# A change to a kernel

A Trainium2 kernel in raw Bass. Each change is traced through the code before it is run; then its result is given, and at the end why.

## The inputs

From the reference program:

~~~python
kernel_name = 'mk_conv_preact_d4_conv_nchw384_r4_98ae3f'
~~~

The reference program's inputs, by name, type and shape:

~~~text
x: float32 [16, 96, 16, 16]
L0_conv_row_a_logit: float32 [16]
L0_conv_row_U: float32 [16, 8]
L0_conv_row_V: float32 [16, 8]
L0_conv_row_Win: float32 [16, 96]
L0_conv_row_bin: float32 [16]
L0_conv_row_Wg: float32 [16, 96]
L0_conv_row_bg: float32 [16]
L0_conv_row_Wout: float32 [96, 16]
L0_conv_row_bout: float32 [96]
L0_conv_row_Wskip: float32 [96, 96]
L0_conv_row_bskip: float32 [96]
L0_conv_col_a_logit: float32 [16]
L0_conv_col_U: float32 [16, 8]
L0_conv_col_V: float32 [16, 8]
L0_conv_col_Win: float32 [16, 96]
L0_conv_col_bin: float32 [16]
L0_conv_col_Wg: float32 [16, 96]
L0_conv_col_bg: float32 [16]
L0_conv_col_Wout: float32 [96, 16]
L0_conv_col_bout: float32 [96]
L0_conv_col_Wskip: float32 [96, 96]
L0_conv_col_bskip: float32 [96]
L0_conv_g1_w: float32 [16, 96]
L0_conv_g1_b: float32 [16]
L0_conv_g2_w: float32 [96, 16]
L0_conv_g2_b: float32 [96]
L0_conv_norm_w: float32 [96]
L0_conv_norm_b: float32 [96]
L1_conv_conv_w: float32 [96, 192]
L1_conv_conv_b: float32 [96]
L1_conv_bn_gamma: float32 [96]
L1_conv_bn_beta: float32 [96]
L1_conv_bn_mean: float32 [96]
L1_conv_bn_var: float32 [96]
L2_conv_weight_coord: float32 [1, 4, 2]
L2_conv_radius: float32 [1, 4, 1, 1]
L2_conv_weights: float32 [1, 96, 4]
L3_conv_fft_filter: float32 [96, 8, 5]
L3_conv_w_in: float32 [96, 96]
L3_conv_w_dw: float32 [96, 1, 3, 3]
L3_conv_w_out: float32 [96, 48]
~~~

## The kernel

This version passes the check below. Parts that the changes do not touch are left out, as marked.

~~~python
import numpy as np
import concourse.bass as bass
from concourse import mybir
from contextlib import ExitStack
B, C, H, W = 16, 96, 16, 16
S, R, GR = 16, 8, 16
NP = 2
PAIRS = B // NP
PIX = H * W
N = NP * PIX
HALF = PIX // 2
LN = H * NP
K2, PAD2, NPT = 11, 5, 4
P8 = 8
NF = P8 * (P8 // 2 + 1)
HID2 = C // 2
MID = 64
CP = MID + HID2
WP = W + 2
HP = H + 1
ROWS = NP * HP - 1
WIN = 3 * P8
BIG = 1e30
GN_EPS, LN_EPS, BN_EPS = 1e-5, 1e-6, 1e-5
STEPS = PAIRS + 5
XW_DVE, XW_POOL = (0, 1), (2, 3)
FILL = 6
def active(step):
    return tuple(age <= step < PAIRS + age for age in range(6))
def gn_range(step):
    on = [b for b, age in ((1, 1), (2, 2), (3, 4)) if age <= step < PAIRS + age]
# ... lines 32 to 43 stand in the diff
    return cols, at
def shape_constants():
    c = {}
    c["group"] = np.kron(np.eye(32), np.ones((3, 3))) / 6.0
    c["ones"] = np.full((C, C), 1.0 / C)
    c["halfid"] = 0.5 * np.eye(C)
    c["id32"] = np.eye(32)
    c["ident"] = np.eye(128)
    c["mhalf"] = np.full((128, 16), -0.5)
    c["mone"] = np.full((128, 16), -1.0)
    yl, xi = np.divmod(np.arange(128), W)
    xo, q = np.arange(W), np.arange(-P8, 2 * P8)
    dx, dy = xi[:, None] - xo[None], yl[:, None] - q[None]
    c["dx"], c["dy"] = dx / PAD2, dy / PAD2
    c["bigx"] = np.where(np.abs(dx) <= PAD2, 0.0, BIG)
    c["oney"] = np.where(np.abs(dy) <= PAD2, 1.0, 1.0 - BIG)
    y, x = np.mgrid[0:P8, 0:P8]
    basis, expand = [], []
    for kx in range(P8 // 2 + 1):
        for ky in range(P8):
            own = np.zeros(NF)
            if kx in (0, P8 // 2):
                if ky > P8 // 2:
                    continue
                own[ky * 5 + kx] += 0.5
                own[(P8 - ky) % P8 * 5 + kx] += 0.5
            else:
                own[ky * 5 + kx] = 1.0
            angle = 2 * np.pi * (ky * y + kx * x) / P8
            if kx in (0, P8 // 2) and ky in (0, P8 // 2):
                basis.append(np.cos(angle) / P8)
                expand.append(own)
            else:
                basis += [np.sqrt(2) / P8 * np.cos(angle), np.sqrt(2) / P8 * np.sin(angle)]
                expand += [own, own]
    basis = np.array(basis)
    dft = np.zeros((P8, 2, P8, 2, 64))
    for b in range(2):
        dft[:, b, :, b, :] = basis.transpose(1, 2, 0)
    c["dft"] = dft.reshape(128, 128)
    c["idft"] = c["dft"].T
    c["expand"] = np.tile(np.array(expand).T, (1, 2))
    return c
def build(nc, x, wts, out):
    F32 = mybir.dt.float32
    ALU = mybir.AluOpType
    ACT = mybir.ActivationFunctionType
    AX = mybir.AxisListType
    cols, NW = weight_layout()
    ctx = ExitStack()
    with ctx:
        def sb(name, shape):
            return ctx.enter_context(nc.sbuf_tensor(name, shape, F32))
        def sem(name):
            return ctx.enter_context(nc.semaphore(name))
        wt = sb("weights", [128, NW])
        def w(name, p0=0, p1=128):
            at, n = cols[name]
            return wt[p0:p1, at:at + n]
        x0, x1, x2, x3 = (sb(f"x{i}", [C, N]) for i in range(4))
        x2_late, x3_late, x3_later = (sb(n, [C, N]) for n in ("x2_late", "x3_late", "x3_later"))
# ... lines 105 to 111 stand in the diff
        squares = sb("squares", [C, 4, NP, 2])
        moments = sb("moments", [C, 2, 4, NP])
        msq = sb("msq", [C, 4, NP])
        gvar = sb("gvar", [C, 4, NP])
        rstd = sb("rstd", [C, 4, NP])
        neg_mean, shift = sb("neg_mean", [C, 4, NP]), sb("shift", [C, 4, NP])
        v0sq = sb("v0sq", [C, N])
        tanh_g, u_half = sb("tanh_g", [32, N]), sb("u_half", [32, N])
        ln_msq, ln_var, ln_rstd = (sb(n, [128, 2 * NP]) for n in ("ln_msq", "ln_var", "ln_rstd"))
        gu_col = sb("gu_col", [32, N])
        gu_row = sb("gu_row", [32, N])
        seq = sb("seq", [128, 2, 2, LN])
# ... lines 124 to 132 stand in the diff
        xw = sb("xw", [128, NPT, 2, NP, C])
        y_pix = sb("y_pix", [128, 2, NP, C])
        t_pix = sb("t_pix", [128, 2 * NP, C])
        filt = sb("filt_spec", [128, C])
        spec = sb("spec", [128, 2 * NP, CP])
# ... lines 138 to 148 stand in the diff
        lines = sb("lines", [128, 2, 2, 256])
        toep = sb("toep", [128, 2, 2, 256])
        rinv, nrinv = sb("rinv", [128, NPT]), sb("nrinv", [128, NPT])
        axd, ax = sb("axd", [128, NPT, W]), sb("ax", [128, NPT, W])
        ayd, ay = sb("ayd", [128, NPT, WIN]), sb("ay", [128, NPT, WIN])
        axa, aya = sb("axa", [128, NPT, W]), sb("aya", [128, NPT, WIN])
        graw = sb("graw", [128, NPT, WIN, W])
        bank = [ctx.enter_context(nc.psum_tensor(f"bank{i}", [128, 512], F32)) for i in range(8)]
        p_gn, p_spec = bank[0], bank[0]
        p_proj = bank[1]
        p_ln, p_toep = bank[2], bank[2]
        p_h, p_ssq = p_ln[:, 0:2 * NP * (GR + 1)].rearrange("p (a b) -> p a b", a=2 * NP), p_ln[:, 128:128 + 2 * NP]
        p_l1, p_h1, p_gate = bank[3], bank[3], bank[3]
        p_conv, p_xt = bank[4], bank[4]
        p_d = bank[5]
        p_t, p_inv = bank[6], bank[6]
        p_back, p_out = bank[7], bank[7]
        names = """weights_in x_loaded gn0_stats gn0_sq gn0_e2 gn0_group gn0_moments gn0_msq gn0_var gn0_neg gn0_rstd
        gn0_shift gn_stats gn_sq gn_e2 gn_group gn_moments gn_msq gn_var gn_neg gn_rstd gn_shift
        v0_ready v1_ready v2_ready v3_ready
        proj_done v0sq_done ssq_done proj_read gu_done gu_row_done seq_loaded toep_done hs_read hs_loaded hs_ready
        ln_msq_done ln_var_done ln_rstd_done h_scaled_done h_in_done h1_pix_done h1_back_done h1_done gate_done
        tanh_gate_done d_from_v_done d_done d_read gated_done x0v0_done x1_done
        vert1_done vert2_done horiz_done max_done l1_done gelu1_done x2_done x2_late_done
        xt_done x_pix_done xw_done xw_pool_done conv2_done y_pix_done back_done x3_done x3_late_done x3_later_done
        t_done t_pix_done spec_done spec_ready inv_done tpad_done taps_ab_done two_taps_done tap_done
        gelu3_done prod3_done out_done x_out_done stored
        setup_pe setup_dve setup_act setup_pool powers_done strip_done gn1_done setup_steps lines_loaded toep_ready""".split()
# ... lines 177 to 189 left out
        def _(sp):
            sp.dma_start(wt[:, :], wts).then_inc(s["weights_in"], 16)
            sp.dma_start(x0[:, :], x[:, 0:N]).then_inc(s["x_loaded"], 16)
# ... lines 193 to 199 left out
            def step(k, first):
# ... lines 201 to 203 left out
                if l0 and first + 1 < PAIRS:
                    x_next = value((k + 1) * N)
                if l3b:
                    done3, stored_at = value(k - 4), value((k - 5) * N)
                if l0:
# ... lines 209 to 215 left out
                    if first + 1 < PAIRS:
                        sp.wait_ge(s["x0v0_done"], now)
                        sp.dma_start(x0[:, :], x[:, bass.ds(x_next, N)]).then_inc(s["x_loaded"], 16)
# ... lines 219 to 221 left out
                    back = v_hs[C + S:128, :].rearrange("s (i b n) -> s i b n", i=NP, b=8)
# ... lines 223 to 225 left out
                if l3b:
                    sp.wait_ge(s["x_out_done"], done3)
                    sp.dma_start(out[:, bass.ds(stored_at, N)], x_out[:, :]).then_inc(s["stored"], 16)
# ... lines 229 to 236 left out
        def _(pe):
            mm = nc.tensor.matmul
            pe.wait_ge(s["weights_in"], 16)
            def gn_product(a, b, event, p_gn=p_gn):
                n = (b - a) * NP * 2
                mm(p_gn[0:C, 0:n], w("group", 0, C),
                   stats[:, a:b, :, :].rearrange("p a i (f t) -> p (a i f) t", f=2)[:, :, 1], start=True, stop=True)
                mm(p_gn[0:C, n:2 * n], w("group", 0, C), halves[:, a:b, :, :].rearrange("p a i f -> p (a i f)"),
                   start=True, stop=True).then_inc(s[event], 1)
            mm(bank[0][0:32, 0:32], w("vt", 0, 16), w("ut", 0, 16), start=True, stop=True).then_inc(s["setup_pe"], 1)
            mm(bank[1][0:32, 0:32], w("ut", 0, 16), w("vt", 0, 16), start=True, stop=True).then_inc(s["setup_pe"], 1)
            for r, k in enumerate((1, 2, 4, 8)):
                n = min(k, 15 - k)
                pe.wait_ge(s["powers_done"], 2 * (r + 1))
                mm(bank[0][0:32, 0:n * 32], pw_b[:, k - 1, :], pw_a[:, 0:n, :], start=True, stop=True
                   ).then_inc(s["setup_pe"], 1)
                if k < 8:
                    mm(bank[1][0:32, 0:k * 32], pw_a[:, k - 1, :], pw_b[:, 0:k, :], start=True, stop=True
                       ).then_inc(s["setup_pe"], 1)
                if k == 1:
                    mm(bank[4][:, 0:C], w("expand", 0, NF), w("filt", 0, NF), start=True, stop=True)
                    mm(bank[3][:, 0:GR], w("nb", 0, C).broadcast_to([C, 128]), w("g1", 0, C), start=True, stop=True)
                    pe.wait_ge(s["gn1_done"], 1)
                    mm(bank[2][0:C, 0:GR], w("ones", 0, C), gn1[:, :], start=True, stop=True).then_inc(s["setup_pe"], 1)
                if k == 2:
                    pe.wait_ge(s["gn0_e2"], 1)
                    gn_product(0, 1, "gn0_group", bank[5])
            pe.wait_ge(s["setup_dve"], 1)
            pe.wait_ge(s["setup_pool"], 1)
            def first_norm_means(k):
                after(pe, "gn_moments", k - 1)
                after(pe, "spec_ready", k - 4)
                pe.wait_ge(s["gn0_e2"], k + 1)
                gn_product(0, 1, "gn0_group")
            def change0_from_states(k):
# ... lines 272 to 283 stand in the diff
            def mean_squares(k):
                j = k
                pe.wait_ge(s["v0sq_done"], j + 1)
                for c in range(2 * NP):
                    last = mm(p_ssq[:, c:c + 1], v0sq[:, c * HALF:(c + 1) * HALF], w("ones", 0, C)[:, 0:1],
                              start=True, stop=True)
                last.then_inc(s["ssq_done"], 1)
            def transpose_convolved(k):
                j = k - 3
                after(pe, "x3_done", j)
                after(pe, "x_out_done", j - 2)
                pe.wait_ge(s["y_pix_done"], j + 1)
                for i in range(NP):
                    for co in range(2):
                        at = i * PIX + co * HALF
                        last = nc.tensor.transpose(p_back[0:C, at:at + HALF], y_pix[:, co, i, :], w("ident"))
                last.then_inc(s["back_done"], 1)
            def norm_means(k, gn):
                after(pe, "spec_ready", k - 4)
                after(pe, "gn0_moments", k + 1)
                pe.wait_ge(s["gn_e2"], k)
                gn_product(*gn, "gn_group")
            def transpose_v2(k):
                after(pe, "v2_ready", k - 1)
                after(pe, "y_pix_done", k - 2)
                for ci in range(2):
                    for i in range(NP):
                        at = i * PIX + ci * HALF
                        o = (ci * NP + i) * C
                        last = nc.tensor.transpose(p_xt[:, o:o + C], v2[:, at:at + HALF], w("ident", 0, C)[:, 0:C])
                last.then_inc(s["xt_done"], 1)
            def mix_channels3(k):
                j = k - 4
                pe.wait_ge(s["v3_ready"], j + 1)
                after(pe, "tpad_done", j)
                for c in range(2 * NP):
                    last = mm(p_t[:, c * C:(c + 1) * C], v3[:, c * HALF:(c + 1) * HALF], w("win3", 0, C),
                              start=True, stop=True)
                last.then_inc(s["t_done"], 1)
            def scan(k):
                j = k
                if isinstance(k, int) and k == 0:
                    pe.wait_ge(s["toep_ready"], 1)
                pe.wait_ge(s["seq_loaded"], 32 * (j + 1))
                pe.wait_ge(s["h_scaled_done"], j + 1)
                for m in range(2):
                    for mo in range(2):
                        for ci in range(2):
                            lhs = toep[:, m, ci, mo * 128:(mo + 1) * 128]
                            if m == 0:
                                dst = p_toep[:, mo * LN:(mo + 1) * LN]
                            else:
                                dst = p_toep[:, 2 * LN:4 * LN].rearrange("p (i a w) -> p a i w", i=NP, a=2)[:, mo]
                            last = mm(dst, lhs, seq[:, m, ci, :], start=ci == 0, stop=ci == 1)
                last.then_inc(s["toep_done"], 1)
            def output_product3(k):
# ... lines 340 to 354 stand in the diff
                pe.wait_ge(s["gn_moments"], k)
                mm(p_spec[:, 0:2 * NP * C], w("dft"), t_pix[:, :, :].rearrange("p a b -> p (a b)"),
                   start=True, stop=True).then_inc(s["spec_done"], 1)
            def transpose_h1(k):
                j = k
                pe.wait_ge(s["h1_pix_done"], j + 1)
                after(pe, "gelu1_done", k - 1)
                for c in range(2 * NP):
                    last = nc.tensor.transpose(p_h1[0:GR, c * HALF:(c + 1) * HALF], h1_pix[:, c, :], w("ident"))
                last.then_inc(s["h1_back_done"], 1)
# ... lines 365 to 371 stand in the diff
                for c in range(2 * NP):
                    last = mm(p_inv[0:CP, c * HALF:(c + 1) * HALF], spec[:, c, :], w("idft"), start=True, stop=True)
                last.then_inc(s["inv_done"], 1)
            def convolve_first_halves(k):
                j = k - 3
                pe.wait_ge(s["xw_done"], j + 1)
                pe.wait_ge(s["xw_pool_done"], j + 1)
                convolution(0)
            def convolve_second_halves(k):
                convolution(1).then_inc(s["conv2_done"], 1)
            def change0_from_v(k):
# ... lines 383 to 389 stand in the diff
                if l0 and first > 0:
                    first_norm_means(k)
                if l1:
                    change0_from_states(k - 1)
                if l2b:
                    convolve_first_halves(k)
                if l0:
                    project(k)
                if gn:
                    norm_means(k, gn)
                if l0:
                    mean_squares(k)
                if l2b:
                    convolve_second_halves(k)
                if l2a:
                    transpose_v2(k)
                if l3a:
                    mix_channels3(k)
                if l0:
                    transpose_h1(k)
                if l2b:
                    transpose_convolved(k)
                if l0:
                    scan(k)
                    gate_product(k)
                if l3a:
                    to_spectrum(k)
                if l0:
                    change0_from_v(k)
# ... lines 419 to 449 left out
            def convolution(co):
                for i, (n, ci) in enumerate([(n, ci) for n in range(NPT) for ci in range(2)]):
                    q = P8 * (1 + co - ci)
                    last = mm(p_conv[:, co * NP * C:(co + 1) * NP * C],
# ... lines 454 to 464 left out
        def _(act):
            f = nc.scalar.activation
            act.wait_ge(s["weights_in"], 16)
            f(sig_a[:, 0:1], w("alog", 0, 32), ACT.Tanh, scale=0.5).then_inc(s["setup_act"], 1)
            def place_row_states(k):
                j = k
                act.wait_ge(s["hs_loaded"], 48 * (j + 1))
                after(act, "d_done", j)
                f(v_hs[C:C + S, :].rearrange("p (i h w) -> p i h w", i=NP, h=H),
                  hs_row[C:C + S, :].rearrange("p (w i h) -> p i h w", i=NP, h=H), ACT.Copy
                  ).then_inc(s["hs_ready"], 1)
            def copy_convolved(k):
# ... lines 477 to 479 left out
                f(y_pix[:, :, :, :].rearrange("p a b c -> p (a b c)"), p_conv[:, 0:2 * NP * C], ACT.Copy
                  ).then_inc(s["y_pix_done"], 1)
            def normalise0(k):
                j = k
                act.wait_ge(s["gn0_shift"], j + 1)
                after(act, "d_from_v_done", j)
                after(act, "x0v0_done", j)
                for i in range(NP):
                    at = slice(i * PIX, (i + 1) * PIX)
                    last = f(v0[:, at], x0[:, at], ACT.Identity, bias=shift[:, 0, i:i + 1], scale=rstd[:, 0, i:i + 1])
                last.then_inc(s["v0_ready"], 1)
            def copy_change0(k):
                j = k
                act.wait_ge(s["d_done"], j + 1)
                after(act, "gated_done", j)
                f(d_half[:, :], p_d[0:C, :], ACT.Identity, bias=dbias[:, :]).then_inc(s["d_read"], 1)
            def square_v0(k):
# ... lines 497 to 499 left out
                f(v0sq[:, :], v0, ACT.Square).then_inc(s["v0sq_done"], 1)
            def gates_and_inputs(k):
                j = k
                act.wait_ge(s["proj_done"], j + 1)
                after(act, "gu_done", j)
                hiw = "p (h i w) -> p i h w"
                f(tanh_g[:, :].rearrange(hiw, i=NP, w=W), img(p_proj, 32, 64), ACT.Tanh, bias=w("bg", 0, 32),
                  scale=0.5)
                f(u_half[:, :].rearrange(hiw, i=NP, w=W), img(p_proj, 0, 32), ACT.Identity, bias=w("bin", 0, 32)
                  ).then_inc(s["proj_read"], 1)
            def square_means(k):
# ... lines 511 to 513 left out
                f(ln_msq[:, :], p_h[:, :, GR], ACT.Square).then_inc(s["ln_msq_done"], 1)
            def order_rows(k):
# ... lines 516 to 518 left out
                f(gu_row[0:S, :].rearrange("p (w i h) -> p i h w", i=NP, h=H),
                  gu_col[0:S, :].rearrange("p (h i w) -> p i h w", i=NP, w=W), ACT.Copy
                  ).then_inc(s["gu_row_done"], 1)
            def two_taps3(k):
# ... lines 523 to 525 left out
                taps = w("wdw", 0, CP)
                f(tap_a[:, :, :], tpad[:, 0:ROWS, 0:W], ACT.Copy, scale=taps[:, 0:1])
                f(tap_b[:, :, :], tpad[:, 0:ROWS, 1:1 + W], ACT.Copy, scale=taps[:, 1:2]
                  ).then_inc(s["taps_ab_done"], 1)
            def normalise3(k):
# ... lines 531 to 533 left out
                for i in range(NP):
                    at = slice(i * PIX, (i + 1) * PIX)
                    last = f(v3[:, at], x3[:, at], ACT.Identity, bias=shift[:, 3, i:i + 1], scale=rstd[:, 3, i:i + 1])
# ... lines 537 to 542 left out
            def copy_v2_pixels(k):
# ... lines 544 to 547 left out
                f(x_pix[:, :, :].rearrange("p a b -> p (a b)"), p_xt[:, 0:2 * NP * C], ACT.Copy
                  ).then_inc(s["x_pix_done"], 1)
            def copy_states(k):
# ... lines 551 to 553 left out
                f(hs[:, :], p_toep[:, 0:4 * LN], ACT.Copy
                  ).then_inc(s["hs_read"], 1)
            def copy_t_pixels(k):
# ... lines 557 to 559 left out
                f(t_pix[:, :, :].rearrange("p a b -> p (a b)"), p_t[:, 0:2 * NP * C], ACT.Copy
                  ).then_inc(s["t_pix_done"], 1)
            def gelu_gate3(k):
                j = k - 5
                act.wait_ge(s["tap_done"], 7 * (j + 1))
                after(act, "prod3_done", j)
                g = img(gelu3, MID, CP)
                for i in range(NP):
                    last = f(g[:, i, :, :], conv[0:HID2, i * HP:i * HP + H, :], ACT.Gelu)
                last.then_inc(s["gelu3_done"], 1)
            def keep_x3(k):
                j = k - 4
                act.wait_ge(s["x3_done"], j + 1)
                after(act, "x3_later_done", j)
                f(x3_late[:, :], x3[:, :], ACT.Copy).then_inc(s["x3_late_done"], 1)
            def gelu_block1(k):
                j = k - 1
                act.wait_ge(s["l1_done"], j + 1)
                after(act, "x2_done", j)
                f(gelu1[:, :], p_l1[0:C, :], ACT.Gelu, bias=bnb[:, :], scale=bns[:, :]).then_inc(s["gelu1_done"], 1)
            def keep_x2(k):
                j = k - 2
                act.wait_ge(s["x2_done"], j + 1)
                after(act, "x3_done", j)
                f(x2_late[:, :], x2[:, :], ACT.Copy).then_inc(s["x2_late_done"], 1)
            def pad_filtered(k):
                j = k - 4
                act.wait_ge(s["inv_done"], j + 1)
                after(act, "tap_done", 7 * j)
                f(tpad[:, 1:1 + NP * HP, 1:1 + W].rearrange("p (i h) w -> p i h w", i=NP)[:, :, 0:H, :],
                  img(p_inv, 0, CP), ACT.Copy).then_inc(s["tpad_done"], 1)
            def copy_h1(k):
# ... lines 592 to 598 stand in the diff
                after(act, "gated_done", j)
                f(tanh_gate[:, :], p_gate[0:C, :], ACT.Tanh, bias=w("g2b", 0, C), scale=0.5
                  ).then_inc(s["tanh_gate_done"], 1)
            def hand_on_x3(k):
                j = k - 5
                act.wait_ge(s["x3_late_done"], j + 1)
                after(act, "x_out_done", j)
                f(x3_later[:, :], x3_late[:, :], ACT.Copy).then_inc(s["x3_later_done"], 1)
            def step(k, first):
                l0, l1, l2a, l2b, l3a, l3b = active(first)
                if l1:
                    place_row_states(k - 1)
                    copy_change0(k - 1)
                if l3b:
                    two_taps3(k)
                if l0:
                    normalise0(k)
                if l3b:
                    hand_on_x3(k)
                if l3a:
                    keep_x3(k)
                if l0:
                    square_v0(k)
                    gates_and_inputs(k)
                    square_means(k)
                    order_rows(k)
                if l3a:
                    normalise3(k)
# ... lines 627 to 652 left out
                if l1:
                    copy_change0(k - 1)
                if l3a:
                    normalise3(k)
                if l2b:
                    copy_convolved(k)
                if l3b:
                    hand_on_x3(k)
                if l3a:
                    keep_x3(k)
                    copy_t_pixels(k)
                if l2a:
                    copy_v2_pixels(k)
                if l3b:
                    gelu_gate3(k)
                if l2a:
                    keep_x2(k)
                if l1:
                    gelu_block1(k)
                if l3a:
                    pad_filtered(k)
            for k in range(FILL):
                step(k, k)
            for k in range(FILL, PAIRS):
                step(k, FILL)
            for k in range(PAIRS, STEPS):
                last_step(k)
        @block.gpsimd
# ... lines 681 to 686 stand in the diff
            pool.wait_ge(s["setup_pool"], 2)
            tt(bnr[:, :], bnv[:, :], w("mhalf", 0, C)[:, 0:1], ALU.pow).then_inc(s["setup_pool"], 1)
            def norm_factors(a, b, moments_done, neg, var, powered, shifted, n, free):
                q = "p a i -> p (a i)"
                m = (b - a) * NP
                pool.wait_ge(s[moments_done], n)
                free()
                tt(neg_mean[:, a:b, :].rearrange(q), moments[:, 0, a:b, :].rearrange(q), w("mone", 0, C)[:, 0:m],
                   ALU.mult).then_inc(s[neg], 1)
                pool.wait_ge(s[var], n)
                tt(rstd[:, a:b, :].rearrange(q), gvar[:, a:b, :].rearrange(q), w("mhalf", 0, C)[:, 0:m], ALU.pow
                   ).then_inc(s[powered], 1)
                pool.wait_ge(s[neg], n)
                pool.wait_ge(s[powered], n)
                tt(shift[:, a:b, :].rearrange(q), neg_mean[:, a:b, :].rearrange(q), rstd[:, a:b, :].rearrange(q),
                   ALU.mult).then_inc(s[shifted], 1)
            def first_norm_factors(k):
                norm_factors(0, 1, "gn0_moments", "gn0_neg", "gn0_var", "gn0_rstd", "gn0_shift", k + 1,
                             lambda: after(pool, "v0_ready", k))
            def layer_norm_factors(k):
                j = k
                pool.wait_ge(s["ln_var_done"], j + 1)
                after(pool, "h_scaled_done", j)
                tt(ln_rstd[:, :], ln_var[:, :], w("mhalf")[:, 0:2 * NP], ALU.pow
                   ).then_inc(s["ln_rstd_done"], 1)
            def add_two_taps(k):
                j = k - 5
                pool.wait_ge(s["taps_ab_done"], j + 1)
                after(pool, "tap_done", 7 * j)
                tt(two_taps[:, :, :], tap_a[:, :, :], tap_b[:, :, :], ALU.add).then_inc(s["two_taps_done"], 1)
# ... lines 717 to 722 left out
            def add_v0(k):
# ... lines 724 to 726 left out
                tt(x0v0[:, :], x0[:, :], v0, ALU.add).then_inc(s["x0v0_done"], 1)
            def weigh_pixels(k):
# ... lines 729 to 731 left out
                for n in XW_POOL:
                    last = tt(xw[:, n, :, :, :].rearrange("p a b c -> p (a b) c"), x_pix[:, :, :],
                              w("wb")[:, n * C:(n + 1) * C].unsqueeze(1).broadcast_to([128, 2 * NP, C]), ALU.mult)
                last.then_inc(s["xw_pool_done"], 1)
            def add_block1(k):
# ... lines 737 to 741 left out
                tt(x2[:, :], x1[:, :], gelu1[:, :], ALU.add).then_inc(s["x2_done"], 1)
            def add_block0(k):
# ... lines 744 to 748 left out
                tt(x1[:, :], x0v0[:, :], gated[:, :], ALU.add).then_inc(s["x1_done"], 1)
# ... lines 750 to 788 left out
        def _(dve):
            tt, ts, stt = nc.vector.tensor_tensor, nc.vector.tensor_scalar, nc.vector.scalar_tensor_tensor
# ... lines 791 to 796 left out
            def half(t):
                return ts(t, t, 0.5, None, ALU.mult)
# ... lines 799 to 802 left out
            def statistics_end(a, b, events, n, taken=None):
# ... lines 804 to 806 left out
                tt(squares[:, a:b, :, :].rearrange(q), t[:, :, 1], t[:, :, 1], ALU.mult).then_inc(s[events[1]], 1)
                dve.wait_ge(s[events[1]], n)
                stt(halves[:, a:b, :, :].rearrange(q), t[:, :, 2], 2.0 / PIX, squares[:, a:b, :, :].rearrange(q),
                    ALU.mult, ALU.add).then_inc(s[events[2]], 1)
            def group_variance(a, b, events, n, p_gn=p_gn):
# ... lines 812 to 816 left out
                tt(msq[:, a:b, :], moments[:, 0, a:b, :], moments[:, 0, a:b, :], ALU.mult).then_inc(s[events[2]], 1)
                dve.wait_ge(s[events[2]], n)
                q = "p a i -> p (a i)"
                stt(gvar[:, a:b, :].rearrange(q), moments[:, 1, a:b, :].rearrange(q), GN_EPS,
                    msq[:, a:b, :].rearrange(q), ALU.add, ALU.subtract).then_inc(s[events[3]], 1)
            dve.wait_ge(s["weights_in"], 16)
            at = cols["proj"][0]
            half(wt[0:C, at:at + 32])
            half(w("bin", 0, 32))
            half(w("bg", 0, 32))
            half(w("g2b", 0, C))
            link(ts(gn1[:, :], w("g1", 0, C), w("nw", 0, C), None, ALU.mult), "gn1_done")
            dve.wait_ge(s["setup_act"], 1)
            link(ts(sig_a[:, 1:2], sig_a[:, 0:1], 0.5, 0.5, ALU.mult, ALU.add))
            dve.wait_ge(s["setup_pe"], 2)
            stt(pw_a[:, 0, :], w("id32", 0, 32), sig_a[:, 1:2], bank[0][0:32, 0:32], ALU.mult, ALU.add
                ).then_inc(s["powers_done"], 1)
            stt(pw_b[:, 0, :], w("id32", 0, 32), sig_a[:, 1:2], bank[1][0:32, 0:32], ALU.mult, ALU.add
                ).then_inc(s["powers_done"], 1)
            got = 2
            def powers(k):
                nonlocal got
                got += 2 if k < 8 else 1
                dve.wait_ge(s["setup_pe"], got)
                n = min(k, 15 - k)
                last = copy(pw_a[:, k:k + n, :].rearrange("p a b -> p (a b)"), bank[0][0:32, 0:n * 32])
                if k < 8:
                    last.then_inc(s["powers_done"], 1)
                    last = copy(pw_b[:, k:k + k, :].rearrange("p a b -> p (a b)"), bank[1][0:32, 0:k * 32])
                last.then_inc(s["powers_done"], 1)
# ... lines 847 to 853 stand in the diff
            statistics_end(0, 1, ("gn0_stats", "gn0_sq", "gn0_e2"), 1)
            powers(2)
            link(nc.vector.tensor_reduce(dbias[:, :], w("dbias", 0, C), AX.X, ALU.add))
            group_variance(0, 1, ("gn0_group", "gn0_moments", "gn0_msq", "gn0_var"), 1, bank[5])
            powers(4)
            ts(dbias[:, :], dbias[:, :], 0.25, None, ALU.mult)
            tt(w("ln", 0, C)[:, 0:GR], gn1[:, :], bank[2][0:C, 0:GR], ALU.subtract)
            tt(hbias[:, :], w("g1b"), bank[3][:, 0:GR], ALU.add)
            powers(8)
            dve.wait_ge(s["powers_done"], 9)
            tt(strip[:, 16:31, :], pw_a[:, :, 0:S], pw_a[:, :, S:2 * S], ALU.add)
            tt(strip[:, 14::-1, :], pw_a[:, :, 0:S], pw_a[:, :, S:2 * S], ALU.add)
            link(tt(strip[:, 15, :], w("id32", 0, 32)[:, 0:S], w("id32", 0, 32)[:, S:2 * S], ALU.add))
            ts(strip[:, 15, :], strip[:, 15, :], 2.0, None, ALU.mult
               ).then_inc(s["strip_done"], 1)
            copy(filt[:, :], bank[4][:, 0:C]).then_inc(s["setup_dve"], 1)
            def toeplitz():
                dve.wait_ge(s["lines_loaded"], 64)
                for m in range(2):
                    for half in range(2):
                        last = copy(toep[:, m, half, :].rearrange("p (a s b) -> p a s b", a=2, b=8),
# ... lines 875 to 881 stand in the diff
                stt(bnb[:, :], bnd[:, :], bns[:, :], w("beta", 0, C), ALU.mult, ALU.add)
                link(nc.vector.reciprocal(rinv[:, :], w("rad")))
                link(ts(nrinv[:, :], rinv[:, :], -1.0, None, ALU.mult))
                wc = w("wc")
                for n in range(NPT):
                    ts(axd[:, n, :], w("dx"), wc[:, 2 * n:2 * n + 1], None, ALU.subtract)
                    last = ts(ayd[:, n, :], w("dy"), wc[:, 2 * n + 1:2 * n + 2], None, ALU.add)
                link(last)
                stt(axa[:, :, :], axd[:, :, :], -1.0, axd[:, :, :], ALU.mult, ALU.max)
                link(stt(aya[:, :, :], ayd[:, :, :], -1.0, ayd[:, :, :], ALU.mult, ALU.max))
                for n in range(NPT):
                    stt(ax[:, n, :], axa[:, n, :], rinv[:, n:n + 1], w("bigx"), ALU.mult, ALU.add)
                    last = stt(ay[:, n, :], aya[:, n, :], nrinv[:, n:n + 1], w("oney"), ALU.mult, ALU.add)
                link(last)
                for n in range(NPT):
                    last = tt(graw[:, n, :, :], ay[:, n, :].unsqueeze(2).broadcast_to([128, WIN, W]),
                              ax[:, n, :].unsqueeze(1).broadcast_to([128, WIN, W]), ALU.subtract)
                link(last)
                link(ts(bumps[:, :, :, :].rearrange("p a b c -> p (a b c)"),
                        graw[:, :, :, :].rearrange("p a b c -> p (a b c)"), 0.0, None, ALU.max))
            def normalise(st):
                for i in range(NP):
                    at = slice(i * PIX, (i + 1) * PIX)
                    last = ts(vs[st][:, at], xs[st][:, at], moments[:, 0, st, i:i + 1], rstd[:, st, i:i + 1],
                              ALU.subtract, ALU.mult)
                return last
            def taps3(k, first_tap, last_tap):
                j = k - 5
                if first_tap == 2:
# ... lines 911 to 914 left out
                taps = w("wdw", 0, CP)
                for t in range(first_tap, last_tap):
# ... lines 917 to 920 left out
                    stt(conv[:, :, :], src, taps[:, t:t + 1], so_far[:, :, :], ALU.mult, ALU.add
# ... lines 922 to 932 left out
            def gated_inputs(k):
# ... lines 934 to 937 left out
                stt(gu_col[:, :], tanh_g[:, :], 1.0, u_half[:, :], ALU.add, ALU.mult).then_inc(s["gu_done"], 1)
            def layer_norm_variance(k):
# ... lines 940 to 943 left out
                stt(ln_var[:, :], p_ssq, LN_EPS, ln_msq[:, :], ALU.add, ALU.subtract
# ... lines 945 to 947 left out
            def normalise1(k):
                j = k - 1
                dve.wait_ge(s["gn_rstd"], k)
                after(dve, "l1_done", j)
# ... lines 952 to 958 left out
            def layer_norm_h1(k):
# ... lines 960 to 962 left out
                tt(h_scaled[:, :, :], p_h[:, :, 0:GR], ln_rstd[:, :].unsqueeze(2).broadcast_to([128, 2 * NP, GR]),
                   ALU.mult).then_inc(s["h_scaled_done"], 1)
                dve.wait_ge(s["h_scaled_done"], j + 1)
                tt(h_in[:, :, :], h_scaled[:, :, :], hbias[:, :].unsqueeze(1).broadcast_to([128, 2 * NP, GR]),
                   ALU.add).then_inc(s["h_in_done"], 1)
            def gate3(k):
# ... lines 969 to 972 left out
                g, p = img(gelu3, MID, CP), img(prod3, MID, CP)
                for i in range(NP):
                    last = tt(p[:, i, :, :], g[:, i, :, :], conv[MID:CP, i * HP:i * HP + H, :], ALU.mult)
                last.then_inc(s["prod3_done"], 1)
            def max_neighbours(k):
# ... lines 978 to 980 left out
                after(dve, "l1_done", j)
                tt(max_all[:, :], max_v2[:, :], max_h[:, :], ALU.max).then_inc(s["max_done"], 1)
            def add_block3(k):
# ... lines 984 to 987 left out
                tt(x_out[:, :], x3_later[:, :], p_out[0:C, :], ALU.add).then_inc(s["x_out_done"], 1)
            def weigh_pixels(k):
# ... lines 990 to 992 left out
                for n in XW_DVE:
                    last = tt(xw[:, n, :, :, :].rearrange("p a b c -> p (a b) c"), x_pix[:, :, :],
                              w("wb")[:, n * C:(n + 1) * C].unsqueeze(1).broadcast_to([128, 2 * NP, C]), ALU.mult)
                last.then_inc(s["xw_done"], 1)
            def add_block2(k):
# ... lines 998 to 1002 left out
                tt(x3[:, :], x2_late[:, :], p_back[0:C, :], ALU.add).then_inc(s["x3_done"], 1)
            def filter_spectrum(k):
# ... lines 1005 to 1007 left out
                z = bass.AP(tensor=spec[:, :, :].tensor, offset=spec[:, :, :].offset,
                            ap=[list(spec[:, :, :].ap[0]), [CP, 2 * NP], [MID, 2], [1, HID2]])
                tt(z, p_spec[:, 0:2 * NP * C].rearrange("p (a b c) -> p a b c", b=2, c=HID2),
                   filt[:, :].rearrange("p (b c) -> p b c", b=2).unsqueeze(1).broadcast_to([128, 2 * NP, 2, HID2]),
                   ALU.mult).then_inc(s["spec_ready"], 1)
# ... lines 1013 to 1023 left out
            def gate0(k):
# ... lines 1025 to 1028 left out
                stt(gated[:, :], tanh_gate[:, :], 1.0, d_half[:, :], ALU.add, ALU.mult).then_inc(s["gated_done"], 1)
            def max_vertical_pairs(k):
                j = k - 1
                v, m1 = img(v1), img(max_v1)
                dve.wait_ge(s["v1_ready"], j + 1)
                after(dve, "max_done", j)
                tt(m1[:, :, 0:H - 2, :], v[:, :, 0:H - 2, :], v[:, :, 2:H, :], ALU.max)
                tt(m1[:, :, H - 2:H, :], v[:, :, H - 2:H, :], v[:, :, 0:2, :], ALU.max).then_inc(s["vert1_done"], 1)
            def max_horizontal(k):
                j = k - 1
                v, m = img(v1), img(max_h)
                tt(m[:, :, :, 2:W - 2], v[:, :, :, 0:W - 4], v[:, :, :, 4:W], ALU.max)
                tt(m[:, :, :, 0:2], v[:, :, :, W - 2:W], v[:, :, :, 2:4], ALU.max)
                tt(m[:, :, :, W - 2:W], v[:, :, :, W - 4:W - 2], v[:, :, :, 0:2], ALU.max
                   ).then_inc(s["horiz_done"], 1)
            def max_vertical(k):
                j = k - 1
                m1, m2 = img(max_v1), img(max_v2)
                dve.wait_ge(s["vert1_done"], j + 1)
                tt(m2[:, :, 2:H, :], m1[:, :, 2:H, :], m1[:, :, 0:H - 2, :], ALU.max)
                tt(m2[:, :, 0:2, :], m1[:, :, 0:2, :], m1[:, :, H - 2:H, :], ALU.max).then_inc(s["vert2_done"], 1)
# ... lines 1050 to 1153 left out
def packed_weights(a):
# ... lines 1155 to 1160 left out
        at = cols[name][0] + c0
# ... lines 1162 to 1164 left out
    put("ln", np.full((C, 1), 1.0 / C), c0=GR)
    for i, d in enumerate(("row", "col")):
        g = {key: a[f"L0_conv_{d}_{key}"] for key in ("a_logit", "U", "V", "Win", "bin", "Wg", "bg", "Wout", "bout",
                                                      "Wskip", "bskip")}
        put("proj", g["Win"].T, c0=i * S)
        put("proj", g["Wg"].T, c0=32 + i * S)
        put("bin", g["bin"], p0=i * S)
        put("bg", g["bg"], p0=i * S)
        put("alog", g["a_logit"], p0=i * S)
        put("vt", g["V"].T, p0=i * R, c0=i * S)
        put("ut", g["U"].T, p0=i * R, c0=i * S)
        put("skr" if i == 0 else "skc", g["Wskip"].T)
        put("dlhs", g["Wout"].T, p0=C + i * S)
        put("dbias", g["bout"], c0=2 * i)
        put("dbias", g["bskip"], c0=2 * i + 1)
    put("g1", a["L0_conv_g1_w"].T)
    put("g1b", np.broadcast_to(a["L0_conv_g1_b"].reshape(1, GR), (128, GR)))
    put("nw", a["L0_conv_norm_w"])
    put("nb", a["L0_conv_norm_b"])
    put("g2", a["L0_conv_g2_w"].T)
    put("g2b", a["L0_conv_g2_b"])
    put("w1", a["L1_conv_conv_w"][:, :C].T)
    put("w2", a["L1_conv_conv_w"][:, C:].T)
    for name, key in (("cb", "conv_b"), ("gamma", "bn_gamma"), ("beta", "bn_beta"), ("mean", "bn_mean"),
                      ("var", "bn_var")):
# ... lines 1190 to 1193 left out
    put("filt", a["L3_conv_fft_filter"].reshape(C, NF).T)
    put("win3", a["L3_conv_w_in"].T)
    put("wout3", a["L3_conv_w_out"].T, p0=MID)
    taps = a["L3_conv_w_dw"].reshape(C, 9)
    put("wdw", taps[:HID2])
    put("wdw", taps[HID2:], p0=MID)
# ... lines 1200 to 1215 left out
~~~

## The check

Each version is built for the chip and then run in the instruction-level simulator with its race detector on. The run must end, and the outputs must be finite and agree with the reference within bounds. A version can fail by a data race, a semaphore race, a deadlock, NaN or inf, wrong values, a read of memory that it has not written, or a refusal by the build. The simulator fills memory that was never written with NaN and refuses most reads of bytes that still belong to an earlier tile.

## Change 1, to the kernel above

~~~diff
--- before.py
+++ after.py
@@ -32,12 +32,12 @@
     return (on[0], on[-1] + 1) if on else None
 def weight_layout():
     cols, at = {}, 0
-    for name, n in [("proj", 64), ("ln", GR + 1), ("group", C), ("ones", C), ("g1", GR), ("nw", 1), ("nb", 1), ("g1b", GR),
-                    ("bin", 1), ("bg", 1), ("alog", 1), ("vt", 32), ("ut", 32), ("id32", 32), ("g2", C), ("g2b", 1),
-                    ("skr", C), ("skc", C), ("halfid", C), ("dlhs", C), ("dbias", 4),
-                    ("w1", C), ("w2", C), ("cb", 1), ("gamma", 1), ("beta", 1), ("mean", 1), ("var", 1),
+    for name, n in [("proj", 128), ("ln", GR + 1), ("group", C), ("ones", C), ("g1", GR), ("nw", 1), ("nb", 1), ("g1b", GR),
+                    ("bin", 1), ("bg", 1), ("alog", 1), ("vt", 32), ("ut", 32), ("id32", 32), ("g2", 128), ("g2b", 1),
+                    ("skr", C), ("skc", C), ("halfid", C), ("dlhs", 128), ("dbias", 4),
+                    ("w1", C), ("w2", 128), ("cb", 1), ("gamma", 1), ("beta", 1), ("mean", 1), ("var", 1),
                     ("wc", 2 * NPT), ("rad", NPT), ("dx", W), ("bigx", W), ("dy", WIN), ("oney", WIN), ("wb", NPT * C),
-                    ("win3", C), ("wout3", C), ("wdw", 9), ("filt", C), ("expand", 128), ("dft", 128), ("idft", 128),
+                    ("win3", C), ("wout3", 128), ("wdw", 9), ("filt", C), ("expand", 128), ("dft", 128), ("idft", 128),
                     ("ident", 128), ("mhalf", 16), ("mone", 16)]:
         cols[name] = (at, n)
         at += n
@@ -105,7 +105,9 @@
         x_out, x0v0 = sb("x_out", [C, N]), sb("x0v0", [C, N])
         v_hs = sb("v_hs", [128, N])
         v0 = v_hs[0:C, :]
-        v1, v2, v3 = (sb(f"v{i}", [C, N]) for i in range(1, 4))
+        v1_rows = sb("v1", [128, N])
+        v1 = v1_rows[0:C, :]
+        v2, v3 = (sb(f"v{i}", [C, N]) for i in range(2, 4))
         xs, vs = [x0, x1, x2, x3], [v0, v1, v2, v3]
         stats = sb("stats", [C, 4, NP, 6])
         halves = sb("halves", [C, 4, NP, 2])
@@ -124,9 +126,11 @@
         hs = sb("hs", [128, 4 * LN])
         hs_row = sb("hs_row", [128, N])
         h_scaled, h_in, h1_pix = (sb(n, [128, 2 * NP, GR]) for n in ("h_scaled", "h_in", "h1_pix"))
-        h1 = sb("h1", [GR, N])
+        h1 = sb("h1", [128, N])
         tanh_gate, d_half, gated = sb("tanh_gate", [C, N]), sb("d_half", [C, N]), sb("gated", [C, N])
-        max_v1, max_v2, max_h, max_all = (sb(f"max{i}", [C, N]) for i in range(4))
+        max_v1, max_v2, max_h = (sb(f"max{i}", [C, N]) for i in range(3))
+        max_rows = sb("max3", [128, N])
+        max_all = max_rows[0:C, :]
         gelu1 = sb("gelu1", [C, N])
         bumps = sb("bumps", [128, NPT, WIN, W])
         x_pix = sb("x_pix", [128, 2 * NP, C])
@@ -138,11 +142,11 @@
         tpad = sb("tpad", [CP, NP * HP + 1, WP])
         tap_a, tap_b, two_taps = (sb(n, [CP, ROWS, W]) for n in ("tap_a", "tap_b", "two_taps"))
         conv = sb("conv", [CP, ROWS, W])
-        gelu3, prod3 = sb("gelu3", [CP, N]), sb("prod3", [CP, N])
+        gelu3, prod3 = sb("gelu3", [CP, N]), sb("prod3", [128, N])
         gn1, hbias = sb("gn1", [C, GR]), sb("hbias", [128, GR])
         dlhs = w("dlhs")
         dsum, dbias = sb("dsum", [C, C]), sb("dbias_half", [C, 1])
-        w12, bnv, bnr, bns, bnd, bnb = sb("w12", [C, C]), *(sb(f"bn{i}", [C, 1]) for i in range(5))
+        w12, bnv, bnr, bns, bnd, bnb = sb("w12", [128, 128]), *(sb(f"bn{i}", [C, 1]) for i in range(5))
         sig_a = sb("sig_a", [32, 2])
         pw_a, pw_b = sb("pw_a", [32, 15, 32]), sb("pw_b", [32, 8, 32])
         strip = sb("strip", [32, 31, S])
@@ -272,12 +276,12 @@
                 j = k
                 pe.wait_ge(s["hs_ready"], j + 1)
                 pe.wait_ge(s["hs_loaded"], 48 * (j + 1))
-                mm(p_d[0:C, :], dlhs[C:128, :], v_hs[C:128, :], start=False, stop=True).then_inc(s["d_done"], 1)
+                mm(p_d[:, :], dlhs[C:128, :], v_hs[C:128, :], start=False, stop=True).then_inc(s["d_done"], 1)
             def project(k):
                 j = k
                 pe.wait_ge(s["v0_ready"], j + 1)
                 after(pe, "proj_read", j)
-                mm(p_proj[0:64, :], w("proj", 0, C), v0, start=True, stop=True).then_inc(s["proj_done"], 1)
+                mm(p_proj[:, :], w("proj", 0, C), v0, start=True, stop=True).then_inc(s["proj_done"], 1)
                 after(pe, "hs_read", j)
                 for c in range(2 * NP):
                     mm(p_h[:, c, :], v0[:, c * HALF:(c + 1) * HALF], w("ln", 0, C), start=True, stop=True)
@@ -340,15 +344,15 @@
                 j = k - 5
                 pe.wait_ge(s["prod3_done"], j + 1)
                 after(pe, "x3_done", j + 3)
-                mm(p_out[0:C, :], w("wout3", MID, CP), prod3[MID:CP, :], start=True, stop=True
+                mm(p_out[:, :], w("wout3"), prod3[:, :], start=True, stop=True
                    ).then_inc(s["out_done"], 1)
             def block1_products(k):
                 j = k - 1
                 pe.wait_ge(s["v1_ready"], j + 1)
                 after(pe, "tanh_gate_done", k + 1)
-                mm(p_l1[0:C, :], w12[:, :], v1[:, :], start=True, stop=False)
+                mm(p_l1[:, :], w12[:, :], v1_rows[:, :], start=True, stop=False)
                 pe.wait_ge(s["max_done"], j + 1)
-                mm(p_l1[0:C, :], w("w2", 0, C), max_all[:, :], start=False, stop=True).then_inc(s["l1_done"], 1)
+                mm(p_l1[:, :], w("w2"), max_rows[:, :], start=False, stop=True).then_inc(s["l1_done"], 1)
             def to_spectrum(k):
                 j = k - 4
                 pe.wait_ge(s["t_pix_done"], j + 1)
@@ -365,7 +369,7 @@
             def gate_product(k):
                 j = k
                 pe.wait_ge(s["h1_done"], j + 1)
-                mm(p_gate[0:C, :], w("g2", 0, GR), h1[:, :], start=True, stop=True).then_inc(s["gate_done"], 1)
+                mm(p_gate[:, :], w("g2"), h1[:, :], start=True, stop=True).then_inc(s["gate_done"], 1)
             def from_spectrum(k):
                 j = k - 4
                 pe.wait_ge(s["spec_ready"], j + 1)
@@ -383,7 +387,7 @@
                 j = k
                 pe.wait_ge(s["v0_ready"], j + 1)
                 after(pe, "d_read", j)
-                mm(p_d[0:C, :], dlhs[0:C, :], v0, start=True, stop=False).then_inc(s["d_from_v_done"], 1)
+                mm(p_d[:, :], dlhs[0:C, :], v0, start=True, stop=False).then_inc(s["d_from_v_done"], 1)
             def step(k, first):
                 l0, l1, l2a, l2b, l3a, l3b = active(first)
                 gn = gn_range(first)
@@ -592,7 +596,7 @@
                 j = k
                 act.wait_ge(s["h1_back_done"], j + 1)
                 after(act, "gate_done", j)
-                f(h1[:, :], p_h1[0:GR, :], ACT.Copy).then_inc(s["h1_done"], 1)
+                f(h1[0:GR, :], p_h1[0:GR, :], ACT.Copy).then_inc(s["h1_done"], 1)
             def tanh_gate0(k):
                 j = k
                 act.wait_ge(s["gate_done"], j + 1)
@@ -681,6 +685,11 @@
         def _(pool):
             tt = nc.gpsimd.tensor_tensor
             nc.gpsimd.memset(tpad[:, :, :], 0.0)
+            nc.gpsimd.memset(h1[:, :], 0.0)
+            nc.gpsimd.memset(prod3[:, :], 0.0)
+            nc.gpsimd.memset(w12[:, :], 0.0)
+            nc.gpsimd.memset(v1_rows[:, :], 0.0)
+            nc.gpsimd.memset(max_rows[:, :], 0.0)
             nc.gpsimd.memset(spec[:, :, HID2:MID], 0.0).then_inc(s["setup_pool"], 1)
             pool.wait_ge(s["weights_in"], 16)
             nc.gpsimd.tensor_scalar(bnv[:, :], w("var", 0, C), BN_EPS, None, ALU.add).then_inc(s["setup_pool"], 1)
@@ -847,7 +856,7 @@
             link(tt(dsum[:, :], w("skr", 0, C), w("skc", 0, C), ALU.add))
             powers(1)
             got += 1
-            stt(dlhs[0:C, :], dsum[:, :], 0.25, w("halfid", 0, C), ALU.mult, ALU.subtract)
+            stt(dlhs[0:C, 0:C], dsum[:, :], 0.25, w("halfid", 0, C), ALU.mult, ALU.subtract)
             ts(dlhs[C:128, :], dlhs[C:128, :], 0.125, None, ALU.mult)
             dve.wait_ge(s["x_loaded"], 16)
             block_statistics(0).then_inc(s["gn0_stats"], 1)
@@ -875,7 +884,8 @@
                                     lines[:, m, half, :].rearrange("p (b a s) -> p a s b", a=2, b=8))
                 last.then_inc(s["toep_ready"], 1)
             def later_weights():
-                tt(w12[:, :], w("w1", 0, C), w("w2", 0, C), ALU.subtract)
+                dve.wait_ge(s["setup_pool"], 3)
+                tt(w12[0:C, 0:C], w("w1", 0, C), w("w2", 0, C)[:, 0:C], ALU.subtract)
                 dve.wait_ge(s["setup_pool"], 3)
                 tt(bnd[:, :], w("cb", 0, C), w("mean", 0, C), ALU.subtract)
                 link(tt(bns[:, :], bnr[:, :], w("gamma", 0, C), ALU.mult))
~~~

### Trace

**Step 1. The diff, in order.**
- `weight_layout`: `proj` goes 64 to 128 columns; `g2`, `dlhs`, `w2`, `wout3` go 96 to 128. All later offsets and `NW` shift by up to 192.
- `v1` becomes rows 0:96 of `v1_rows` [128, 512]; `v2`, `v3` keep their names.
- `h1` becomes [128, 512]; `max_all` becomes rows 0:96 of `max_rows`.
- `prod3` becomes 128 rows; `w12` becomes [128, 128].
- PE: products into `p_d` (bank 5), `p_proj` (1), `p_out` (7), `p_l1` (3) and `p_gate` (3) write 128 partitions. Four of them (`wout3`, `w12`, `w2`, `g2`) also contract over 128 rows.
- ACT: `copy_h1` writes `h1[0:GR, :]`.
- Pool: five memsets precede the `spec` memset.
- DVE: `dlhs[0:C, 0:C]` is written; `later_weights` waits `setup_pool` 3 earlier and writes `w12[0:C, 0:C]`.

**Step 2. Layout.** Are all views still in place? `w()` takes its offset and width from `cols`, and `put` computes `at = cols[name][0] + c0`, so both move together. `half(wt[0:C, at:at + 32])` still covers `Win`, while `Wg` goes at `c0=32`. Columns 64..127 of `proj` are padding. Whether `packed_weights` starts from zeros is in left-out lines. The printed code already depends on such filling: `dlhs` is filled by `put` only at rows 96.., `ln` only in column 16, and the whole [128, NW] tensor is loaded. The `.T` arrays put are smaller than the padded widths; `proj` was already put in pieces. No printed line contradicts zero fill.

**Step 3. Shapes.** `w12[0:C, 0:C]` [96, 96] takes `w("w1", 0, C)` [96, 96] and `w("w2", 0, C)[:, 0:C]` [96, 96]. `dlhs[0:C, 0:C]` takes `dsum` and `halfid`, both [96, 96]. `dlhs[C:128, :]` is scaled in place at [32, 128]. `tpad` and `conv` are untouched. `h1[0:GR, :]` matches `p_h1[0:GR, :]`, [16, 512].
Matmuls: `w("proj", 0, C)` [96, 128] with `v0` [96, 512] gives [128, 512]. `dlhs[C:128, :]` [32, 128] with `v_hs[C:128, :]` [32, 512] gives the same. `w("wout3")` and `prod3` share K=128, as do `w12`/`v1_rows`, `w("w2")`/`max_rows` and `w("g2")`/`h1`. Each output is 512 fp32, which is 2 KiB, exactly one bank.

**Step 4. v1 and max_all as views.** `v1[:, :]`, `vs[st][:, at]`, `v2[:, ...]` and `max_all[:, :]` index normally. `img(v1)` now takes an AP. The body of `img` is left out; a view of 96 rows has the shape that the old tensor had, and `v0` already sits in `vs` as such a view.

**Step 5. Never-written rows.** Could a new K row hold NaN, making 0 × NaN? `h1` rows 16:128, `prod3` rows 0:64 and 112:128, `v1_rows` and `max_rows` rows 96:128, and `w12` outside its 96×96 block are each covered by a full-tile memset to 0.0. No later printed writer touches them: ACT writes `h1[0:GR]`, `gate3` writes `img(prod3, MID, CP)`, and `max_neighbours` writes the 96-row view. Zero times zero leaves the sums unchanged.

**Step 6. Are the memsets ordered before the PE reads?** Only the `spec` memset increments `setup_pool`. Each Q7 core performs its own share of instructions in order, and the Trainium skill's GPSIMD reference says an instruction completes only when all eight cores are done. Completion of the last memset thus implies that every core finished the earlier ones. PE executes `pe.wait_ge(s["setup_pool"], 1)` before any step, so `gate_product(0)` and all later products follow it.

**Step 7. Memset against the first real writer.** `w12`: DVE now waits for 3 before the subtract; the increments are memset (1), add (2), power (3), and Pool's own wait for 2 is met by its own two. No cycle arises, since none of these depends on `later_weights`. The second wait for 3 passes at once.
`h1`: ACT waits `h1_back_done` ≥ 1, raised by a PE transpose after PE's `setup_pool` wait. `v1`: `normalise1(1)` waits `gn_rstd` ≥ 1, raised by Pool's `norm_factors` after the memsets. `max_all` is written after the maxima of that `v1`, and `prod3` at step 5 after the whole chain. All are closed transitively.

**Step 8. w12 to PE.** `block1_products` waits `v1_ready` ≥ 1, a DVE increment. The call site of `later_weights` is left out, and its relation to that increment is unchanged. At k=1, a middle step such as 4, and k=8, the same waits `j + 1` = 1, 4, 8 apply.

**Step 9. PSUM, newly written quadrant 3.** Do readers collide there? Bank 3: the setup read `bank[3][:, 0:GR]` by DVE touches all quadrants, but it precedes `setup_dve`, on which PE waits. Later readers take `p_l1[0:C]`, `p_gate[0:C]` and `p_h1[0:GR]`. Quadrants 0..2 keep the existing waits. Bank 5: ACT reads `p_d[0:C]`; bank 1: ACT reads 0:64; bank 7: DVE reads 0:C. In the steps quadrant 3 of these banks has only PE as user. Bank 1 quadrant 2 likewise gains only a writer.

**Step 10. Accumulation bits.** The `p_d` pair is start=True at M=128 in `change0_from_v(k)`, then start=False at M=128 in `change0_from_states(k)` one step later. The skill's PSUM page has start clear the bank over the written quadrants, now all four, and the second product adds. `p_l1` pairs likewise, with only a wait between its halves. No one reads rows 96:128.

**Step 11. h1 reuse and space.** `copy_h1` still waits `gate_done` ≥ j before rewriting rows 0:16, and the constant rows need no wait. Growth per partition is 192·4 + 32·4 = 896 B, since fewer-row tiles reserved the same bytes already. The printed tiles are mostly 2 KiB or less each, well under the limit.

**Step 12. Weighing.** No fault is found. The riskiest new access is PE reading `h1[16:128]`, closed by `pe.wait_ge(s["setup_pool"], 1)`; next is the `w12` overwrite, closed by the added wait for 3. What remains open is the unseen zero fill in `packed_weights` and the body of `img`. The forecast is a pass.

Verdict before the run: it passes the check (chance of passing: 90 in 100).

### Result

The version passed the check. It also gave the right result on a Trainium2 chip.

## Why change 1 passed

A near version failed with a data race:

~~~text
RaceCondition: Serialization hazard (Pool instruction with Q7 core 6 writing SBUF partitions 96-111 then Pool instruction with Q7 core 0 writing SBUF partitions 96-111): the earlier instruction is Pool instruction #8 and engine Pool is only synchronized with Pool instructions through #4 when the current instruction issues; two Q7 cores both reading, or both writing, the same 16 SBUF partitions at the same time can corrupt data and hang the Pool engine (seen on trn2 hardware). Make the Pool engine wait for the earlier instruction's completion before it issues the current one.
Earlier instruction:
I-1546 :  PL Memset out=[dt.float32@w12_set:[[128, 128], [1, 128]]] mode=Const constant=0 
[cut]
~~~

From that version to this one:

~~~diff
--- before.py
+++ after.py
@@ -689,6 +689,6 @@
             nc.gpsimd.memset(prod3[:, :], 0.0)
             nc.gpsimd.memset(w12[:, :], 0.0)
-            nc.gpsimd.memset(v1_rows[C:128, :], 0.0)
-            nc.gpsimd.memset(max_rows[C:128, :], 0.0)
+            nc.gpsimd.memset(v1_rows[:, :], 0.0)
+            nc.gpsimd.memset(max_rows[:, :], 0.0)
             nc.gpsimd.memset(spec[:, :, HID2:MID], 0.0).then_inc(s["setup_pool"], 1)
             pool.wait_ge(s["weights_in"], 16)
~~~

The place where this could most easily have broken is the run of new Pool memsets that nothing separates with a wait. The message states the rule that decides it: two Q7 cores must not both write the same 16 SBUF partitions at once, and Pool must wait for the earlier instruction if they could. Cores are counted from an operand's start partition.

In the near version, `nc.gpsimd.memset(w12[:, :], 0.0)` starts at partition 0, so core 6 writes partitions 96-111. The differing line `memset(v1_rows[C:128, :], 0.0)` starts at 96, so its core 0 writes 96-111. The message names the `w12` memset and a later core 0 write. The later instruction is likely that `v1_rows` memset, since it comes next.

Here `nc.gpsimd.memset(v1_rows[:, :], 0.0)` and `nc.gpsimd.memset(max_rows[:, :], 0.0)` start at 0, as do `tpad`, `h1`, `prod3`, `w12` and `spec`. Core k therefore meets only its own 16 partitions, and since the memsets write different tensors, no wait is needed between them.

The wider memsets also write rows 0:96, which hold real data later. The DVE writes come after Pool increments: `later_weights` waits for `setup_pool` 3, and `normalise1` waits for `gn_rstd`. The simulator and the chip both passed this version.

The trace in hindsight. Steps 5 to 7 decided the forecast. Step 6 holds that "every core finished the earlier ones" but never checks the start partitions, on which the fixed core map depends; steps 7 and 12 pass over this hazard too. Step 5 ends in "Zero times zero", but the padding rows of `g2`, `w2` and `wout3` are filled in left-out lines. With the data rows zero, finite values there are enough.

Step 2's support is false: "already depends on such filling: `dlhs`", and `ln`. Before the change, `dlhs` rows 0:96 and `ln` columns 0:16 are overwritten before PE uses them. A real printed dependence is `vt` and `ut`, whose off-diagonal blocks no printed `put` fills.

Recounted, 64 + 4·32 = 192 columns, and (192 + 32)·4 = 896 B. Steps 2, 4 and 8 leaned on left-out lines: the fill in `packed_weights`, `img`, and the call site of `later_weights`. The pass settles that these serve this check.

To carry over. When Pool instructions are added back to back with no wait, compare the start partitions of their operands: different starts can put two Q7 cores on the same 16 partitions, even where the tensors differ.
